# A change to a kernel

A Trainium2 kernel in raw Bass for eight cores. Each change is traced through the code before it is run; then its result is given, and at the end why.

## The inputs

From the reference program:

~~~python
kernel_name = 'mk_seq_preln_d1_jaxref_1024_3f6bd9'
def setup_inputs(seed: int = 0):
    np.random.seed(seed)
    _w = jnp.asarray
    def _L0_attn_setup():
        import jax, jax.numpy as jnp
        import numpy as np
        import math
        DK = 1024
        key = jax.random.key(seed)
        k1, k2 = jax.random.split(key)
        x = jax.random.normal(k1, (4, 2048, 1024), dtype=jnp.float32)
        W = jax.random.normal(k2, (1024, 3 * DK), dtype=jnp.float32) * (1.0 / math.sqrt(1024))
        b = jnp.zeros((3 * DK,), dtype=jnp.float32)
        return {'x': x, 'W': W, 'b': b}
    _L0_attn_in = _L0_attn_setup()
    def _L0_ffn_setup():
        import jax, jax.numpy as jnp
        import numpy as np
        D = 1024
        F = 1024
        E = 8
        K = 2
        B, T = (2, 2048)
        def _moe_forward(x, router_w, w1, w2, shared_gate_up, shared_down, shared_gate_w):
            b, t, d = x.shape
            xf = x.reshape(-1, d)
            n = xf.shape[0]
            logits = xf @ router_w
            probs = jax.nn.softmax(logits, axis=-1)
            topw, topi = jax.lax.top_k(probs, K)
            combine = jnp.zeros((n, E), dtype=probs.dtype).at[jnp.arange(n)[:, None], topi].add(topw)
            h = jax.nn.silu(jnp.einsum('nd,edf->nef', xf, w1))
            ye = jnp.einsum('nef,efd->ned', h, w2)
            routed = jnp.einsum('ne,ned->nd', combine, ye)
            gu = xf @ shared_gate_up
            gate, up = (gu[:, :F], gu[:, F:])
            shared = jax.nn.silu(gate) * up @ shared_down
            shared = jax.nn.sigmoid(xf @ shared_gate_w) * shared
            return (routed + shared).reshape(b, t, d)
        key = jax.random.key(seed)
        ks = jax.random.split(key, 7)
        std = 0.02
        x = jax.random.normal(ks[0], (B, T, D), dtype=jnp.float32)
        router_w = jax.random.normal(ks[1], (D, E), dtype=jnp.float32) * std
        w1 = jax.random.normal(ks[2], (E, D, F), dtype=jnp.float32) * std
        w2 = jax.random.normal(ks[3], (E, F, D), dtype=jnp.float32) * std
        shared_gate_up = jax.random.normal(ks[4], (D, 2 * F), dtype=jnp.float32) * std
        shared_down = jax.random.normal(ks[5], (F, D), dtype=jnp.float32) * std
        shared_gate_w = jax.random.normal(ks[6], (D, 1), dtype=jnp.float32) * std
        return {'x': x, 'router_w': router_w, 'w1': w1, 'w2': w2, 'shared_gate_up': shared_gate_up, 'shared_down': shared_down, 'shared_gate_w': shared_gate_w}
    _L0_ffn_in = _L0_ffn_setup()
    _d = {
        "L0_attn_x": _L0_attn_in["x"],
        "L0_attn_W": _L0_attn_in["W"],
        "L0_attn_b": _L0_attn_in["b"],
        "L0_ffn_router_w": _L0_ffn_in["router_w"],
        "L0_ffn_w1": _L0_ffn_in["w1"],
        "L0_ffn_w2": _L0_ffn_in["w2"],
        "L0_ffn_shared_gate_up": _L0_ffn_in["shared_gate_up"],
        "L0_ffn_shared_down": _L0_ffn_in["shared_down"],
        "L0_ffn_shared_gate_w": _L0_ffn_in["shared_gate_w"],
    }
    _x0 = _d["L0_attn_x"]
    _d["L0_attn_x"] = jax.random.normal(jax.random.fold_in(jax.random.key(seed), 1), (2, 8192, 1024), dtype=_x0.dtype)
    del _x0
    return _d
~~~

## The kernel

This version passes the check below. Parts that the changes do not touch are left out, as marked.

~~~python
import numpy as np
import concourse.bass as bass
import concourse.mybir as mybir
from concourse.bass_utils import run_bass_kernel_spmd
F32 = mybir.dt.float32
BF16 = mybir.dt.bfloat16
U32 = mybir.dt.uint32
AF = mybir.ActivationFunctionType
ALU = mybir.AluOpType
AX = mybir.AxisListType
D = 1024
NT = 16
NKB = 8
SEQ = 8192
NEG_BIG = -9.0e15
EPS = 1e-5
# ... lines 17 to 22 stand in the diff
TILE_OF = [(s % STREAMS) * (NS // STREAMS) + s // STREAMS for s in range(NS)]
UNITS = [(kb, t) for kb in range(NKB) for t in range(2 * kb, NT)]
NU = len(UNITS)
FIRST = {kb: UNITS.index((kb, 2 * kb)) for kb in range(NKB)}
LAST = {kb: UNITS.index((kb, NT - 1)) for kb in range(NKB)}
PROJECT_AT = {1: 1, 3: 2, 4: 3, 5: 4, 7: 5, 8: 6, 9: 7}
FILLERS = {73: [(0, 0)], 74: [(0, 1), (0, 2)], 75: [(1, 0)], 76: [(1, 1)], 77: [(1, 2)], 78: [(2, 0), (2, 1)], 79: [(2, 2)]}
def halves(x):
    kb, t = UNITS[x]
# ... lines 32 to 36 left out
    def wait_ge(self, sem, value):
        if value > self.seen.get(id(sem), 0):
            self.seen[id(sem)] = value
            self.e.wait_ge(sem, value)
class Job:
    def __init__(self, name, row, key, xn, xt):
        self.name, self.row, self.key, self.xn, self.xt = name, row, key, xn, xt
        self.next = None
        self.load_no = self.stats_no = self.norm_no = self.turn_no = None
def build_program():
# ... lines 47 to 70 left out
    O = [at(f"O{t}", 1024, F32, 4096 * t) for t in range(NT)]
    QT = at("QT", 8 * 2048, BF16, 65536)
    XT = [at("XT0", 8192, BF16, 98304), at("XT1", 8192, BF16, 131072)]
    XN = [at("XN0", 8192, BF16, 114688), at("XN1", 8192, BF16, 147456)]
    M = at("M", 8192, BF16, 163840)
    WV = at("WV", 8192, BF16, 163840)
    xr = at("xr", 1024, F32, 188416)
    P = [at(f"P{i}", 1024, BF16, 192512 + 2048 * i) for i in range(NP)]
    PT = [at(f"PT{i}", 1024, BF16, 200704 + 2048 * i) for i in range(3)]
    mask = at("mask", 512, BF16, 206848)
    bvr = at("bvr", 512, BF16, 207872)
    sel = [at(f"sel{i}", 128, BF16, 208896 + 256 * i) for i in range(2)]
    small_at = [209408]
# ... lines 84 to 89 stand in the diff
    def small(name, cols, dty=F32):
        nbytes = (cols * (2 if dty == BF16 else 4) + 31) // 32 * 32
        t = at(name, cols, dty, small_at[0])
        small_at[0] += nbytes
        return t
    WQT = at("WQT", 8192, BF16, 0)
    WKT = at("WKT", 8192, BF16, 16384)
    bvs = at("bvs", 512, F32, 204800)
    HB = at("HB", 8 * 2048, BF16, 98304)
# ... lines 99 to 109 left out
    WGU.append(WGU[3])
    SG = [at(f"SG{i}", 512, BF16, 204800 + 1024 * i) for i in range(2)]
    eps = small("eps", 1)
    ones = small("ones", 128, BF16)
    bqk_sb = small("bqk_sb", 16)
    bqk_bf = small("bqk_bf", 16, BF16)
    bb = small("bb", 8)
    bb_bf = small("bb_bf", 8, BF16)
    u_sb = small("u_sb", 8)
# ... lines 119 to 128 stand in the diff
    lb = small("lb", 4)
    ebias = small("ebias", 4)
    corr = small("corr", 4)
    lsum = small("lsum", 4)
    invl = small("invl", 2)
    rwg = small("rwg", 72, BF16)
    const = small("const", 145)
    iota8, io16, lt8 = const[:, 0:8], const[:, 8:24], const[:, 24:88]
    tile_of, pcol, trash, tokid = const[:, 88:127], const[:, 127:128], const[:, 128:129], const[:, 129:145]
# ... lines 138 to 167 left out
    po = [psum("po0"), psum("po1")]
    bank = [sp[0][:, 0:512], sp[0][:, 512:1024], sp[1][:, 0:512], sp[1][:, 512:1024],
            po[0][:, 0:512], po[0][:, 512:1024], po[1][:, 0:512], po[1][:, 512:1024]]
    ring = bank[4:8]
    ring_bf = [v.bitcast(BF16) for v in ring]
    S = nc.alloc_semaphore
    def many(name, k):
        return [S(f"{name}{i}") for i in range(k)]
    d_bqk, d_mask, d_const, d_rw, d_bv = S("d_bqk"), S("d_mask"), S("d_const"), S("d_rw"), S("d_bv")
# ... lines 177 to 183 stand in the diff
    d_cast = S("d_cast")
    d_rows = many("d_rows", 3)
    d_xg = many("d_xg", 3)
    d_sum = many("d_sum", 3)
    s_m, s_uw = S("s_m"), S("s_uw")
    s_pj, s_sq, s_qk, s_av = S("s_pj"), S("s_sqm"), S("s_qk"), S("s_av")
    s_wv, s_lg, s_gu, s_dp = S("s_wv"), S("s_lg"), S("s_gu"), S("s_dp")
    s_rk, s_tx, s_g1, s_th, s_g2 = S("s_rk"), S("s_tx"), S("s_g1"), S("s_th"), S("s_g2")
    s_tn, s_pt, s_at, s_xf = S("s_tn"), S("s_pt"), S("s_at"), S("s_xf")
    v_const, v_sel, v_bv, v_bqk = S("v_const"), S("v_sel"), S("v_bv"), S("v_bqk")
    v_m, v_uw, v_st, v_mv, v_nb = S("v_m"), S("v_uw"), S("v_st"), S("v_mv"), S("v_nb")
    v_qt, v_sq, v_mk, v_mx, v_nm, v_o = S("v_qt"), S("v_sq"), S("v_mk"), S("v_mx"), S("v_nm"), S("v_o")
# ... lines 196 to 202 stand in the diff
    xn_at = lambda z, j: XN[z][:, j * 1024:(j + 1) * 1024]
    xt_at = lambda z, j: XT[z][:].rearrange("p (h d n) -> p h d n", h=2, d=8)[:, j // 4, :,
                                                                             (j % 4) * 128:(j % 4) * 128 + 128]
    xo_at = lambda t: XT[1][:, (t // 2 % 4) * 2048:(t // 2 % 4) * 2048 + 2048].rearrange(
        "p (d n) -> p d n", d=8)[:, :, (t % 2) * 128:(t % 2) * 128 + 128]
    qt_cols = lambda t: QT[:].rearrange("p (d n) -> p d n", d=8)[:, :, t * 128:t * 128 + 128]
    kv, own = {}, {}
    for j in range(8):
        kv[0, j] = Job(("kv", 0, j), j * 128, ("O", 8 + j), xn_at(0, j), xt_at(0, j))
    own_keys = [("x", 0), ("x", 1)] + [("O", t) for t in range(8, 16)] + [("x", 0), ("x", 1), ("O", 15), ("O", 14)]
    for t in range(2, 16):
        own[t] = Job(("own", t), (t // 2) * 1024 + (t % 2) * 512, own_keys[t - 2], xn_at(1, (t - 2) % 8), xo_at(t))
# ... lines 215 to 235 stand in the diff
            if i < len(jobs):
                out_.append(("stats", jobs[i]))
            if 0 <= i - 1 < len(jobs):
                out_.append(("norm", jobs[i - 1]))
            if 0 <= i - 2 < len(jobs):
                out_.append(("turn", jobs[i - 2]))
        return out_
    START = in_steps([kv[0, j] for j in range(4)])
    MORE = in_steps([kv[0, j] for j in range(4, 8)] + [own[2], own[3]])
    RETIRE = {}
    for t in range(NT):
        x0 = 15 + t if t < 2 else UNITS.index((t // 2, t)) + 3
# ... lines 248 to 250 left out
        RETIRE.setdefault(x0 + 3, []).append(("xf", t))
        RETIRE.setdefault(x0 + 4, []).append(("c", t))
        RETIRE.setdefault(x0 + 5, []).append(("d", t))
    NX = max(RETIRE) + 1
    for x in RETIRE:
        RETIRE[x].sort(key=lambda v: ("d", "c", "xf", "b", "at", "a").index(v[0]))
    NORMS = {x: [] for x in range(NX)}
    first_steps = in_steps([own[t] for t in range(4, NT)])
    last_steps = in_steps([kv[1, j] for j in range(8)])
    for x in range(NU):
        kb = UNITS[x][0]
        if kb == 0:
            n = -(-len(first_steps) // max(1, 8 - x)) if first_steps else 0
            NORMS[x] += first_steps[:n]
            first_steps = first_steps[n:]
            if x >= 8:
                n = -(-len(last_steps) // max(1, 15 - x))
                NORMS[x] += last_steps[:n]
                last_steps = last_steps[n:]
        elif kb < NKB - 1:
            f, l = FIRST[kb], LAST[kb]
            if x == f + 1:
                steps = in_steps([kv[kb + 1, j] for j in range(8)])
            if x > f:
                end = l if l - f <= 3 else l - 1
# ... lines 276 to 281 stand in the diff
    loads = {}
    retire_stats, retire_norm, p_no, ring_no = {}, {}, {}, {}
    def count_steps(steps):
        for what, jb in steps:
            if what == "stats":
                jb.stats_no = counts["stats"]
                counts["stats"] += 1
            elif what == "norm":
                jb.norm_no = counts["norm"]
                counts["norm"] += 1
    def count_turn(jb):
        jb.turn_no = counts["turn"]
        counts["turn"] += 1
        ring_no["tn", jb.name] = len(ring_no)
    def count_project(p):
        for d2 in range(8):
            ring_no["pj", p, d2] = len(ring_no)
        ring_no["sq", p] = len(ring_no)
    count_steps(START)
    count_steps(MORE)
    for what, jb in START:
        if what == "turn":
            count_turn(jb)
    for what, jb in MORE:
        if what == "turn":
            count_turn(jb)
            if jb is kv[0, 4]:
# ... lines 309 to 314 stand in the diff
            ring_no["pt", x - 1] = len(ring_no)
        if 0 <= x - 2 < NU:
            for h in range(2):
                ring_no["av", x - 2, h] = len(ring_no)
        if x < NU:
            p_no["soft", x] = len(p_no)
        for what, t in RETIRE.get(x, []):
            if what == "a":
                p_no["a", t] = len(p_no)
            elif what == "b":
                for h in range(2):
                    ring_no["wv", t, h] = len(ring_no)
                retire_stats[t], retire_norm[t] = counts["stats"], counts["norm"]
                counts["stats"] += 1
                counts["norm"] += 1
            else:
# ... lines 331 to 339 stand in the diff
        jb.load_no = loads[jb.key] = loads.get(jb.key, 0) + 1
    norm_of_stats = {jb.stats_no: jb.norm_no for jb in [*kv.values(), *own.values()]}
    norm_of_stats |= {retire_stats[t]: retire_norm[t] for t in range(NT)}
    p_users = list(p_no)
    ring_users = list(ring_no)
    def normed(jb):
# ... lines 346 to 351 stand in the diff
        return s_av, 2 * LAST[kb] + 2
    def projected(p):
        return s_sq, p + 1
    def pt_done(x):
        return v_pt, x + 1
    def at_done(t):
        return a_at, t + 1
    def xf_done(t):
        return v_xf, t + 1
# ... lines 361 to 365 left out
    def ring_emptied(n):
# ... lines 367 to 372 left out
        if kind in ("av", "wv"):
            return {"av": v_o, "wv": v_r}[kind], 2 * i + ring_users[n][2] + 1
        if kind == "tn":
            return turned((kv if i[0] == "kv" else own)[i[1:] if i[0] == "kv" else i[1]])
        if kind in ("lg", "rk"):
            return v_rt, RT * i + {"lg": 1, "rk": 16}[kind]
        return {"sq": v_sq, "pt": v_pt, "at": a_at, "xf": v_xf}[kind], i + 1
# ... lines 380 to 385 left out
    def co(x):
        return x - FIRST[1] + 1
    def previous(x):
        kb, t = UNITS[x]
        return UNITS.index((kb - 1, t))
    last_of_tile = [UNITS.index((t // 2, t)) for t in range(NT)]
    def sync_program(e):
        w = Once(e)
        def load(jb):
            e.dma_start(out=stage[jb.key][:], in_=xkv[jb.row:jb.row + 128, :]).then_inc(d_stage[jb.key], 16)
        def load_next(jb):
            if jb.next is not None:
                w.wait_ge(*normed(jb))
                load(jb.next)
        def load_xr(t):
            row = (t // 2) * 1024 + (t % 2) * 512
            if t > 0:
                w.wait_ge(v_r, 2 * t)
            e.dma_start(out=xr[:], in_=xkv[row:row + 128, :]).then_inc(d_xr, 16)
        e.dma_start(out=bqk_sb[:], in_=bqk).then_inc(d_bqk, 16)
        for j in range(4):
            load(kv[0, j])
# ... lines 408 to 411 left out
        for j in range(4, 8):
            load(kv[0, j])
        load(own[2])
        load(own[3])
        w.wait_ge(v_const, 3)
        for i in range(4):
            e.dma_start(out=bvs[32 * i:32 * i + 1, :], in_=bvh[:, (i % 2) * 512:(i % 2) * 512 + 512]).then_inc(d_bv, 16)
        w.wait_ge(v_const, 5)
        e.dma_start(out=xs_rows.rearrange("(e r) c -> e r c", e=8)[:, 0, :], in_=XF[0][0:8, :]).then_inc(d_bv, 16)
        for what, jb in START + MORE:
            if what == "norm":
                load_next(jb)
        for x in range(NX):
            if PROJECT_AT.get(x) == 7:
                load_xr(0)
# ... lines 427 to 442 stand in the diff
        e.wait_ge(d_out, 16 * NT)
    def pool_program(e):
        w = Once(e)
        def load_gu(fc):
            e.dma_start(out=WGU[fc][:], in_=wguh[fc]).then_inc(d_gu[fc if fc < 7 else 3], 16)
        last_row = e.to_reg(1023)
        def cast_piece(n):
            ex, c = n // 8, n % 8
            src, dst = (w1p, wb1) if c < 4 else (w2p, wb2)
            c = c % 4 * 2048
            e.dma_start(out=dst[ex * 128:ex * 128 + 128, c:c + 2048], in_=src[ex][:, c:c + 2048]).then_inc(d_cast, 16)
        def scatter_rows(t):
            w.wait_ge(v_rt, RT * (t + 1))
            w.wait_ge(a_xn, retire_norm[t] + 1)
# ... lines 457 to 487 left out
        for x in range(NX):
            if PROJECT_AT.get(x) == 7:
                w.wait_ge(*projected(7))
                e.dma_start(out=WV[:], in_=wvh).then_inc(d_wv, 16)
            if x - 2 == LAST[6]:
# ... lines 493 to 495 left out
            for what, t in RETIRE.get(x, []):
                if what == "d":
# ... lines 498 to 504 left out
        w.wait_ge(*normed(kv[7, 6]))
        w.wait_ge(*normed(kv[7, 7]))
        w.wait_ge(v_r, 2 * NT)
        for n in range(len(p_users) - NP, len(p_users)):
            w.wait_ge(*p_read(n))
        e.dma_start(out=DW[:], in_=dwh).then_inc(d_dw, 16)
# ... lines 511 to 530 left out
        w.wait_ge(d_out, 16 * NT)
# ... lines 532 to 541 left out
        for s in range(NS - 3, NS):
            e.wait_ge(d_sum[s % 3], 16 * (s // 3 + 1))
    def vector_program(e):
        w = Once(e)
        def stats(buf, n, sem, value):
            z = n % 4
            w.wait_ge(sem, value)
            w.wait_ge(*stats_free(n))
            e.bn_stats(out=st[z][:, 0:6], in_=buf[:, 0:512])
# ... lines 551 to 567 stand in the diff
                i = ring_no["pj", p, d2] % 4
                w.wait_ge(s_pj, 8 * p + d2 + 1)
                e.tensor_scalar(out=QT[:, d2 * 2048 + p * 256:d2 * 2048 + p * 256 + 256], in0=ring[i][:, 0:256],
                                scalar1=u_sb[:, d2:d2 + 1], scalar2=None, op0=ALU.add).then_inc(v_qt, 1)
            w.wait_ge(s_sq, p + 1)
            w.wait_ge(v_uw, 3)
            e.tensor_scalar(out=s_q[:, 2 * p:2 * p + 2], in0=ring[ring_no["sq", p] % 4][:, 0:2], scalar1=b0[:], scalar2=None,
                            op0=ALU.add).then_inc(v_sq, 1)
        def softmax(x):
            kb, t = UNITS[x]
# ... lines 578 to 598 left out
        def turned_p(x):
# ... lines 600 to 605 left out
            e.tensor_copy(PT[x % 3][:, 0:n], ring_bf[ring_no["pt", x] % 4][:, 0:n]).then_inc(v_pt, 1)
        def turned_xf(t):
            w.wait_ge(s_xf, t + 1)
            w.wait_ge(s_wv, 2 * t + 2)
            e.tensor_copy(qt_cols(t), ring_bf[ring_no["xf", t] % 4].rearrange("p (d n) -> p d n", d=8)).then_inc(v_xf, 1)
        def av(x):
            kb, t = UNITS[x]
            z = x % 4
            for h in range(2):
                i = ring_no["av", x, h] % 4
                w.wait_ge(s_av, 2 * x + h + 1)
                dst = O[t][:, h * 512:h * 512 + 512]
                if kb == 0:
                    w.wait_ge(s_uw, 3)
                    if t >= 8:
                        users = [jb for jb in [*kv.values(), *own.values()] if jb.key == ("O", t)]
                        for jb in users:
                            w.wait_ge(*normed(jb))
                    e.tensor_copy(dst, ring[i]).then_inc(v_o, 1)
                else:
                    w.wait_ge(a_co, co(x))
                    w.wait_ge(v_o, 2 * previous(x) + h + 1)
                    e.scalar_tensor_tensor(out=dst, in0=dst, scalar=corr[:, z:z + 1], in1=ring[i],
                                           op0=ALU.mult, op1=ALU.add).then_inc(v_o, 1)
# ... lines 630 to 632 left out
                w.wait_ge(a_ab, t - 1)
            e.reciprocal(invl[:, t % 2:t % 2 + 1], den[:, t:t + 1]).then_inc(v_iv, 1)
        def retire_b(t):
            for h in range(2):
                i = ring_no["wv", t, h] % 4
                dst = O[t][:, h * 512:h * 512 + 512]
                w.wait_ge(s_wv, 2 * t + h + 1)
                w.wait_ge(d_xr, 16 * (t + 1))
                w.wait_ge(a_ab, t + 1)
# ... lines 642 to 648 stand in the diff
            row = XF[t % 3][:].bitcast(F32)
            w.wait_ge(s_lg, t + 1)
            if t > 1:
                w.wait_ge(v_rt, RT * (t - 1))
            e.tensor_copy(lg[i][:], ring[ring_no["lg", t] % 4][:, 0:9]).then_inc(v_rt, 1)
            w.wait_ge(v_rt, k + 1)
            e.max(m8[i][:], lg[i][:, 0:8]).then_inc(v_rt, 1)
            w.wait_ge(v_rt, k + 2)
            e.tensor_scalar(out=rsm[i][:, 0:1], in0=m8[i][:, 0:1], scalar1=-1.0, scalar2=None,
                            op0=ALU.mult).then_inc(v_rt, 1)
# ... lines 659 to 676 left out
            e.tensor_scalar(out=row[:, 513:515], in0=e3[i][:, 0:2], scalar1=rsm[i][:, 2:3], scalar2=None,
                            op0=ALU.mult).then_inc(v_rt, 1)
# ... lines 679 to 685 left out
        def retire_d(t):
# ... lines 687 to 691 left out
            counted = ring[ring_no["rk", t] % 4]
# ... lines 693 to 695 left out
            e.tensor_tensor(out=picked[i][:].rearrange("p (k e) -> p k e", k=2),
                            in0=oh[i][:].rearrange("p (k e) -> p k e", k=2),
                            in1=pos[i][:].unsqueeze(1).to_broadcast([128, 2, 8]), op=ALU.mult).then_inc(v_rt, 1)
# ... lines 699 to 701 left out
            e.scalar_tensor_tensor(out=places[:, 2 * t:2 * t + 2], in0=ixf[i][:], scalar=float(PLACES), in1=rank[i][:],
                                   op0=ALU.mult, op1=ALU.add).then_inc(v_rt, 1)
        def tables():
# ... lines 705 to 718 left out
            e.tensor_tensor(out=b1_[:, 0:64].rearrange("p (e k) -> p e k", e=8),
                            in0=n_tiles[:].unsqueeze(1).to_broadcast([128, 8, 8]),
                            in1=lt8.rearrange("p (e k) -> p e k", e=8), op=ALU.mult).then_inc(v_tab, 1)
# ... lines 722 to 733 left out
            e.tensor_scalar(out=widx[:, 0:3], in0=es[:, 0:3], scalar1=128.0, scalar2=pcol, op0=ALU.mult,
                            op1=ALU.add).then_inc(v_tab, 1)
            e.tensor_scalar(out=tmp2[:, 3:NS], in0=es[:, 3:NS], scalar1=128.0, scalar2=pcol, op0=ALU.mult,
                            op1=ALU.add).then_inc(v_tab, 1)
            w.wait_ge(v_tab, 11)
            e.scalar_tensor_tensor(out=widx[:, 3:NS], in0=same[:, 3:NS], scalar=65536.0, in1=tmp2[:, 3:NS],
                                   op0=ALU.mult, op1=ALU.add).then_inc(v_tab, 1)
            e.tensor_tensor(out=se(b0_), in0=by_e(iota8), in1=by_s(es[:]), op=ALU.is_equal).then_inc(v_tab, 1)
            w.wait_ge(v_tab, 13)
            e.tensor_tensor(out=se(b1_), in0=se(b0_), in1=by_e(tile0[:]), op=ALU.mult).then_inc(v_tab, 1)
# ... lines 744 to 746 left out
            e.tensor_tensor(out=se(b1_), in0=se(b0_), in1=by_e(run[:]), op=ALU.mult).then_inc(v_tab, 1)
# ... lines 748 to 750 left out
            e.tensor_scalar(out=row_of[:], in0=of_tile[:], scalar1=128.0, scalar2=pcol, op0=ALU.mult,
# ... lines 752 to 759 left out
            e.scalar_tensor_tensor(out=xidx[:], in0=es[:], scalar=float(PLACES), in1=row_of[:], op0=ALU.mult,
                                   op1=ALU.add).then_inc(v_tab, 1)
        def row_facts(s):
            g = XG[s % 3][:].bitcast(F32)
            w.wait_ge(d_xg[s % 3], 16 * (s // 3 + 1))
            e.scalar_tensor_tensor(out=tmp2[:, 2 * s:2 * s + 1], in0=g[:, 515:516], scalar=es[:, s:s + 1], in1=g[:, 513:514],
                                   op0=ALU.is_equal, op1=ALU.mult)
            e.scalar_tensor_tensor(out=tmp2[:, 2 * s + 1:2 * s + 2], in0=g[:, 512:513], scalar=trash, in1=valid[:, s:s + 1],
                                   op0=ALU.subtract, op1=ALU.mult).then_inc(v_rf, 1)
# ... lines 769 to 782 left out
        def gate_up(fc, g):
# ... lines 784 to 789 left out
            e.tensor_tensor(out=HB[:, fc * 2048 + g * 512:fc * 2048 + g * 512 + 512], in0=SG[n % 2][:],
                            in1=sp[n % 2][:, 512:1024], op=ALU.mult).then_inc(v_hb, 1)
# ... lines 792 to 804 left out
        e.tensor_tensor(out=bb[:], in0=bqk_sb[:, 0:8], in1=bqk_sb[:, 8:16], op=ALU.mult).then_inc(v_bqk, 1)
        w.wait_ge(v_bqk, 2)
        e.tensor_copy(bb_bf[:], bb[:]).then_inc(v_bqk, 1)
        norm_steps(START)
        for b in range(0, 8, 2):
            w.wait_ge(s_m, b + 1)
            e.tensor_scalar(out=M[:, b * 1024:b * 1024 + 512], in0=bank[b], scalar1=1.0 / 32.0, scalar2=None,
                            op0=ALU.mult).then_inc(v_m, 1)
        for b in range(0, 8, 2):
            w.wait_ge(s_m, 8 + b + 1)
            e.tensor_scalar(out=M[:, b * 1024 + 512:b * 1024 + 1024], in0=bank[b % 4], scalar1=1.0 / 32.0, scalar2=None,
                            op0=ALU.mult).then_inc(v_m, 1)
# ... lines 817 to 821 left out
        e.tensor_scalar(out=u_sb[:], in0=bank[0][:, 0:8], scalar1=1.0 / 32.0, scalar2=None, op0=ALU.mult).then_inc(v_uw, 1)
        e.tensor_scalar(out=w_bf[:], in0=bank[1][:, 0:8], scalar1=1.0 / 32.0, scalar2=None, op0=ALU.mult).then_inc(v_uw, 1)
        w.wait_ge(s_uw, 3)
        e.tensor_scalar(out=b0[:], in0=bank[2][:, 0:1], scalar1=1.0 / 32.0, scalar2=None, op0=ALU.mult).then_inc(v_uw, 1)
        norm_steps(MORE[:6])
        project(0)
        norm_steps(MORE[6:])
        for x in range(NX):
            if x < NU:
# ... lines 831 to 833 left out
            if 0 <= x - 1 < NU:
                turned_p(x - 1)
            if 0 <= x - 2 < NU:
                av(x - 2)
            for what, t in RETIRE.get(x, []):
                if what != "at":
                    {"a": retire_a, "b": retire_b, "xf": turned_xf, "c": retire_c, "d": retire_d}[what](t)
            for fc, g in FILLERS.get(x, []):
                gate_up(fc, g)
            norm_steps(NORMS[x])
        tables()
        for n in range(sum(map(len, FILLERS.values())), 32):
            gate_up(*gu_order[n])
# ... lines 847 to 852 stand in the diff
                for s in range(2):
                    row_facts(s)
                    turned_x(s)
        for s in range(NS):
            if s + 2 < NS:
                row_facts(s + 2)
            turned_h(s)
            if s + 2 < NS:
                turned_x(s + 2)
    def scalar_program(e):
        w = Once(e)
        def norm(buf, dst, n, no, sem, value):
            z = n % 4
            w.wait_ge(v_mv, n + 1)
            w.wait_ge(v_const, 1)
# ... lines 868 to 876 stand in the diff
                    continue
                kind, b = jb.name[0], jb.name[1]
                gone = (v_const, 1)
                if kind == "own" and b >= 10:
                    gone = (s_tn, own[b - 8].turn_no + 1)
                elif kind == "kv" and b == 1:
                    gone = (s_tn, own[jb.name[2] + (10 if jb.name[2] < 6 else 2)].turn_no + 1)
# ... lines 884 to 893 stand in the diff
                    w.wait_ge(*projected(b // 2 - 4))
                if kind == "kv" and b == 1:
                    w.wait_ge(*projected(7))
                if kind == "kv" and b > 1:
                    w.wait_ge(*block_done(b - 2))
                    if jb.name[2] >= 4:
                        w.wait_ge(*normed(kv[b, 2]))
                        w.wait_ge(*normed(kv[b, 3]))
                e.activation(out=jb.xt, in_=ring_bf[ring_no["tn", jb.name] % 4].rearrange("p (d n) -> p d n", d=8),
                             func=AF.Identity).then_inc(a_tn, 1)
        def turned_at(t):
            w.wait_ge(s_at, t + 1)
            w.wait_ge(s_qk, last_of_tile[t] + 1)
            e.activation(out=qt_cols(t), in_=ring_bf[ring_no["at", t] % 4].rearrange("p (d n) -> p d n", d=8),
                         func=AF.Identity).then_inc(a_at, 1)
        def project(p):
            w.wait_ge(v_uw, 1)
            for d2 in range(1, 8, 2):
                i = ring_no["pj", p, d2] % 4
                w.wait_ge(s_pj, 8 * p + d2 + 1)
                e.activation(out=QT[:, d2 * 2048 + p * 256:d2 * 2048 + p * 256 + 256], in_=ring[i][:, 0:256],
                             func=AF.Identity, bias=u_sb[:, d2:d2 + 1]).then_inc(a_qt, 1)
        def softmax(x):
            kb, t = UNITS[x]
# ... lines 918 to 922 left out
            e.activation(out=ebias[:, z:z + 1], in_=new, func=AF.Identity, bias=s_q[:, t:t + 1]).then_inc(a_eb, 1)
# ... lines 924 to 927 left out
            e.activation(out=P[p_no["soft", x] % NP][:, 0:n], in_=sp[j][:, 0:n], func=AF.Exp, bias=ebias[:, z:z + 1],
                         accum_out=lsum[:, z:z + 1]).then_inc(a_ex, 1)
            if kb > 0:
                w.wait_ge(v_o, 2 * (x - 4) + 2)
                e.activation(out=corr[:, z:z + 1], in_=old, func=AF.Exp, scale=-1.0, bias=new).then_inc(a_co, 1)
# ... lines 933 to 935 left out
                e.activation(out=den[:, t:t + 1], in_=den[:, t:t + 1], func=AF.Identity, scale=corr[:, z:z + 1],
                             bias=lsum[:, z:z + 1]).then_inc(a_dn, 1)
            else:
                w.wait_ge(a_ex, x + 1)
                e.activation(out=den[:, t:t + 1], in_=lsum[:, z:z + 1], func=AF.Identity).then_inc(a_dn, 1)
        def retire_a(t):
# ... lines 942 to 944 left out
            e.activation(out=P[p_no["a", t] % NP][:], in_=O[t][:], func=AF.Identity,
                         scale=invl[:, t % 2:t % 2 + 1]).then_inc(a_ab, 1)
        def retire_b(t):
            norm(O[t], xf_rows[t % 3], retire_stats[t], retire_norm[t], *rows_scattered(t))
        def retire_c(t):
            i = t % 2
            w.wait_ge(v_rt, RT * t + 3)
            e.activation(out=pe8[i][:], in_=lg[i][:, 0:8], func=AF.Exp, bias=rsm[i][:, 0:1], accum_out=rsm[i][:, 1:2])
            e.activation(out=e3[i][:, 0:2], in_=m8[i][:, 0:2], func=AF.Exp, bias=rsm[i][:, 0:1])
            e.activation(out=e3[i][:, 2:3], in_=lg[i][:, 8:9], func=AF.Exp, scale=-1.0).then_inc(a_rt, 1)
        def gate(fc, g):
            n = gu_no[fc, g]
            w.wait_ge(s_gu, 2 * n + 1)
            if n >= 2:
                w.wait_ge(v_hb, n - 1)
            w.wait_ge(s_av, 2 * NU)
            w.wait_ge(*pt_done(NU - 1))
            e.activation(out=SG[n % 2][:], in_=sp[n % 2][:, 0:512], func=AF.Silu).then_inc(a_sg, 1)
        norm_steps(START)
        for b in range(1, 8, 2):
# ... lines 965 to 980 stand in the diff
                project(PROJECT_AT[x])
            for what, t in RETIRE.get(x, []):
                if what in ("a", "at", "b", "c"):
                    {"a": retire_a, "at": turned_at, "b": retire_b, "c": retire_c}[what](t)
# ... lines 985 to 991 stand in the diff
        for s in range(NS + 1):
            if s < NS:
                for h in range(2):
                    w.wait_ge(s_g1, 2 * s + h + 1)
                    if s >= 2:
                        w.wait_ge(s_th, s - 1)
                    e.activation(out=HS[s % 2][:, h * 512:h * 512 + 512], in_=bank[h], func=AF.Silu).then_inc(a_h, 1)
            if s >= 1:
# ... lines 1000 to 1003 left out
                e.activation(out=YB[(s - 1) % 3][:], in_=po[(s - 1) % 2][:], func=AF.Identity,
                             scale=coef[:, s - 1:s]).then_inc(a_y, 1)
    def tensor_program(e):
        w = Once(e)
        def project(p):
            if p == 0:
                jobs = [kv[0, 0], kv[0, 4]]
# ... lines 1011 to 1013 left out
            else:
                jobs = [own[2 * p], own[2 * p + 1]]
# ... lines 1016 to 1020 left out
            w.wait_ge(*turned(jobs[0]))
            w.wait_ge(*turned(jobs[1]))
            for d2 in range(8):
                n = ring_no["pj", p, d2]
# ... lines 1025 to 1029 left out
            n = ring_no["sq", p]
            w.wait_ge(*ring_emptied(n - 4))
            w.wait_ge(v_uw, 2)
            for a in range(2):
                for d in range(8):
                    mm = e.matmul(ring[n % 4][:, a:a + 1], lhs(d, a), w_bf[:, d:d + 1], start=(d == 0), stop=(d == 7))
            mm.then_inc(s_sq, 1)
        def turn(n, rows, k, done):
            w.wait_ge(d_const, 32)
            w.wait_ge(*ring_emptied(n - 4))
# ... lines 1040 to 1050 stand in the diff
        def turn_at(t):
            w.wait_ge(a_ab, t + 1)
            turn(ring_no["at", t], P[p_no["a", t] % NP], 8, s_at)
        def turn_xf(t):
            w.wait_ge(a_xn, retire_norm[t] + 1)
            turn(ring_no["xf", t], xf_rows[t % 3], 8, s_xf)
        def qk(x):
            kb, t = UNITS[x]
            j = x % 2
            if x == 0:
                w.wait_ge(v_uw, 3)
            elif x == 1:
# ... lines 1063 to 1067 left out
            for h in range(halves(x)):
                for i in range(4):
                    w.wait_ge(*turned(kv[kb, h * 4 + i]))
# ... lines 1071 to 1074 left out
        def av(x):
            kb, t = UNITS[x]
            nch = 4 * halves(x)
            w.wait_ge(*pt_done(x))
            for i in range(nch):
                w.wait_ge(*normed(kv[kb, i]))
            for h in range(2):
                n = ring_no["av", x, h]
# ... lines 1083 to 1088 left out
        def retire_b(t):
            w.wait_ge(*at_done(t))
            w.wait_ge(d_wv, 16)
            w.wait_ge(v_bv, 2)
            w.wait_ge(v_sel, 6)
            for h in range(2):
                n = ring_no["wv", t, h]
# ... lines 1096 to 1100 left out
        def retire_c(t):
            w.wait_ge(*xf_done(t))
            w.wait_ge(d_rw, 16)
            n = ring_no["lg", t]
# ... lines 1105 to 1109 left out
        def retire_d(t):
            w.wait_ge(v_rt, RT * t + 7)
            w.wait_ge(d_const, 32)
            n = ring_no["rk", t]
# ... lines 1114 to 1155 left out
        def gate_up(fc, g):
            n = gu_no[fc, g]
            w.wait_ge(d_gu[fc if fc < 7 else 3], 32 if fc == 7 else 16)
            if n < 2:
                w.wait_ge(a_ex, NU - 1 + n)
# ... lines 1161 to 1173 left out
                mm = e.matmul(bank[b], WQT[:, c * 1024 + b * 128:c * 1024 + b * 128 + 128],
                              WKT[:, c * 1024:c * 1024 + 512], start=(c == 0), stop=(c == 7))
                if c == 7:
                    mm.then_inc(s_m, 1)
        for b in range(8):
            w.wait_ge(a_m if b % 2 else v_m, b // 2 + 1 if b < 4 else b // 2 + 3)
            for c in range(8):
                w.wait_ge(d_wk[c], 16)
                mm = e.matmul(bank[b % 4], WQT[:, c * 1024 + b * 128:c * 1024 + b * 128 + 128],
# ... lines 1183 to 1189 stand in the diff
        w.wait_ge(v_const, 2)
        for o, W_, s0 in ((0, WKT, 0), (1, WQT, 8)):
            for d in range(8):
                for c in range(8):
                    mm = e.matmul(bank[o][:, d:d + 1], W_[:, c * 1024 + d * 128:c * 1024 + d * 128 + 128],
                                  bqk_bf[:, s0 + c:s0 + c + 1], start=(c == 0), stop=(c == 7))
            mm.then_inc(s_uw, 1)
# ... lines 1197 to 1208 stand in the diff
                turn_p(x - 1)
            if 0 <= x - 2 < NU:
                av(x - 2)
            for what, t in RETIRE.get(x, []):
                if what != "a":
# ... lines 1214 to 1220 stand in the diff
            w.wait_ge(*ring_emptied(n))
        w.wait_ge(d_dw, 16)
        for t in range(NT):
            j = t % 2
            if t >= 2:
                w.wait_ge(v_y, t - 1)
            for fc in range(8):
                w.wait_ge(v_hb, gu_no[fc, t // 4] + 1)
            for fc in range(8):
# ... lines 1230 to 1265 left out
def _mask_for(c):
# ... lines 1267 to 1269 left out
    for n, s in enumerate(_tiles(c)):
        if s == c:
            m[:, n * 128:(n + 1) * 128] = np.where(j <= i, 0.0, NEG_BIG)
        elif s > c:
# ... lines 1274 to 1317 left out
~~~

## The check

Each version is built for the chip and then run in the instruction-level simulator with its race detector on. The run must end, and the outputs must be finite and agree with the reference within bounds. A version can fail by a data race, a semaphore race, a deadlock, NaN or inf, wrong values, a read of memory that it has not written, or a refusal by the build. The simulator fills memory that was never written with NaN and refuses most reads of bytes that still belong to an earlier tile.

## Change 1, to the kernel above

~~~diff
--- before.py
+++ after.py
@@ -17,6 +17,7 @@
 NP = 4
 NS = 39
 TX_AT = 11
+SPILL = 6
 CASTS = 52
 STREAMS = 3
 PLACES = 2048
@@ -84,6 +85,8 @@
     stage = {("x", i): at(f"xs{i}", 1024, F32, 180224 + 4096 * i) for i in range(2)}
     for t in range(8, 16):
         stage["O", t] = O[t]
+    for t in range(SPILL):
+        stage["S", t] = O[t]
     for z in range(2):
         for i in range(2):
             stage["Y%d" % z, i] = at(f"Y{z}{i}", 1024, F32, (98304, 131072)[z] + 8192 + 4096 * i)
@@ -119,10 +122,11 @@
     w_bf = small("w_bf", 8, BF16)
     b0 = small("b0", 1)
     st = [small(f"st{i}", 12) for i in range(4)]
-    mvr = [small(f"mvr{i}", 5) for i in range(4)]
+    mvr = [small(f"mvr{i}", 6) for i in range(4)]
     mv = [v[:, 0:2] for v in mvr]
     rs = [v[:, 2:4] for v in mvr]
     nb = [v[:, 4:5] for v in mvr]
+    shift = [v[:, 5:6] for v in mvr]
     s_q = small("s_q", NT)
     nm = small("nm", NT * 2)
     den = small("den", NT)
@@ -177,7 +181,7 @@
     d_w = many("d_wqk", 8)
     d_wk = many("d_wkh", 8)
     d_stage = {key: S("st_%s%d" % key) for key in stage}
-    d_xr, d_wv, d_dw, d_out = S("d_xr"), S("d_wv"), S("d_dw"), S("d_out")
+    d_xr, d_wv, d_dw, d_out, d_spill, d_back = S("d_xr"), S("d_wv"), S("d_dw"), S("d_out"), S("d_spill"), S("d_back")
     d_gu = many("d_gu", 7)
     d_w1 = many("d_w1", STREAMS)
     d_w2 = many("d_w2", STREAMS)
@@ -196,7 +200,7 @@
     v_iv, v_r, v_rt, v_hb, v_y = S("v_iv"), S("v_r"), S("v_rt"), S("v_hb"), S("v_y")
     v_pt, v_xf = S("v_pt"), S("v_xf")
     v_tab, v_tx, v_th, v_rf, v_cf = S("v_tab"), S("v_tx"), S("v_th"), S("v_rf"), S("v_cf")
-    a_tn, a_at = S("a_tn"), S("a_at")
+    a_tn, a_at, a_sh = S("a_tn"), S("a_at"), S("a_sh")
     a_m, a_qt, a_ln, a_rs, a_xn = S("a_m"), S("a_qt"), S("a_ln"), S("a_rs"), S("a_xn")
     a_eb, a_ex, a_co, a_dn = S("a_eb"), S("a_ex"), S("a_co"), S("a_dn")
     a_ab, a_rt, a_sg, a_h, a_y = S("a_ab"), S("a_rt"), S("a_sg"), S("a_h"), S("a_y")
@@ -215,21 +219,31 @@
     keys1 = [("x", 0), ("x", 1), ("O", 15), ("O", 14), ("x", 0), ("x", 1), ("x", 0), ("x", 1)]
     for kb in range(1, NKB):
         z = kb % 2
-        keys = [("x", 0), ("x", 1), ("Y%d" % z, 0), ("Y%d" % z, 1), ("x", 0), ("x", 1), ("x", 0), ("x", 1)]
+        keys = keys1
+        if kb > 1:
+            keys = [("x", 0), ("x", 1), ("Y%d" % z, 0), ("Y%d" % z, 1), ("x", 0), ("x", 1), ("x", 0), ("x", 1)]
+        if kb > 2:
+            keys[4:8] = [("S", i) for i in range(4)]
+        if kb > 3:
+            keys[2:4] = [("S", 4), ("S", 5)]
         for j in range(8):
-            kv[kb, j] = Job(("kv", kb, j), kb * 1024 + j * 128, (keys1 if kb == 1 else keys)[j], xn_at(z, j), xt_at(z, j))
+            kv[kb, j] = Job(("kv", kb, j), kb * 1024 + j * 128, keys[j], xn_at(z, j), xt_at(z, j))
     for chain in ([own[2], own[12], kv[1, 0], kv[1, 4], kv[1, 6]], [own[3], own[13], kv[1, 1], kv[1, 5], kv[1, 7]],
                   [kv[0, 7], own[11], own[14], kv[1, 2]], [kv[0, 6], own[10], own[15], kv[1, 3]],
                   *[[kv[0, j], own[j + 4]] for j in range(6)]):
         for p, q in zip(chain, chain[1:]):
             p.next = q
-    for kb in range(1, NKB - 1):
-        for i in range(2):
-            kv[kb, 6 + i].next = kv[kb + 1, i]
-    for kb in range(2, NKB):
-        for i in range(2):
-            kv[kb, i].next = kv[kb, 4 + i]
-            kv[kb, 4 + i].next = kv[kb, 6 + i]
+    for i in range(2):
+        kv[1, 6 + i].next = kv[2, i]
+        kv[2, i].next = kv[2, 4 + i]
+        kv[2, 4 + i].next = kv[2, 6 + i]
+        kv[2, 6 + i].next = kv[3, i]
+        kv[3, i].next = kv[4, i]
+    for i in range(4):
+        kv[3, 4 + i].next = kv[4, 4 + i]
+    for kb in range(4, NKB - 1):
+        for j in range(8):
+            kv[kb, j].next = kv[kb + 1, j]
     def in_steps(jobs):
         out_ = []
         for i in range(len(jobs) + 2):
@@ -276,6 +290,12 @@
                 n = -(-len(steps) // max(1, end + 1 - x))
                 NORMS[x] += steps[:n]
                 steps = steps[n:]
+    def turns_of(steps):
+        return [jb for what, jb in steps if what == "turn"]
+    def turns_early(x):
+        return turns_of(NORMS[x - 1]) if 0 < x and x - 1 not in LAST.values() else []
+    def turns_late(x):
+        return turns_of(NORMS[x]) if x in LAST.values() else []
     RT = 19
     TAB = 23
     counts = {"stats": 0, "norm": 0, "turn": 0}
@@ -309,6 +329,8 @@
                 count_project(0)
     gu_order = []
     for x in range(NX):
+        for jb in turns_early(x):
+            count_turn(jb)
         if x in PROJECT_AT:
             count_project(PROJECT_AT[x])
         if 0 <= x - 1 < NU:
@@ -331,9 +353,8 @@
                 ring_no[{"c": "lg", "d": "rk"}.get(what, what), t] = len(ring_no)
         gu_order += FILLERS.get(x, [])
         count_steps(NORMS[x])
-        for what, jb in NORMS[x]:
-            if what == "turn":
-                count_turn(jb)
+        for jb in turns_late(x):
+            count_turn(jb)
     gu_order += [(fc, g) for fc in range(8) for g in range(4) if (fc, g) not in gu_order]
     gu_no = {v: n for n, v in enumerate(gu_order)}
     for jb in sorted([*kv.values(), *own.values()], key=lambda jb: jb.stats_no):
@@ -346,6 +367,8 @@
         return a_xn, jb.norm_no + 1
     def turned(jb):
         return a_tn, jb.turn_no + 1
+    def spilled(n):
+        return d_spill, 16 * n
     def stats_free(n):
         return a_xn, norm_of_stats[n - 4] + 1 if n >= 4 else 0
     def block_done(kb):
@@ -427,16 +450,31 @@
             for what, t in RETIRE.get(x, []):
                 if what == "b" and t + 1 < NT:
                     load_xr(t + 1)
-            if x < NU and 1 <= UNITS[x][0] < NKB - 1 and x == FIRST[UNITS[x][0]] + 1:
-                kb = UNITS[x][0]
-                for i in (2, 3):
-                    if kb >= 3:
-                        w.wait_ge(*normed(kv[kb - 1, i]))
+                elif what == "xf" and t < SPILL:
+                    w.wait_ge(v_r, 2 * t + 2)
+                    e.dma_start(out=out[t * 128:(t + 1) * 128, :], in_=O[t][:]).then_inc(d_spill, 16)
+            for kb in (1, 2):
+                if x == FIRST[kb] + 1:
                     w.wait_ge(*block_done(kb - 1))
-                    load(kv[kb + 1, i])
+                    for i in (2, 3):
+                        load(kv[kb + 1, i])
+            if x == FIRST[2]:
+                for i in range(4):
+                    w.wait_ge(*spilled(4))
+                    w.wait_ge(a_xn, retire_norm[i] + 1)
+                    load(kv[3, 4 + i])
+            if x == FIRST[3]:
+                for i in range(2):
+                    w.wait_ge(*spilled(6))
+                    w.wait_ge(a_xn, retire_norm[4 + i] + 1)
+                    load(kv[4, 2 + i])
             for what, jb in NORMS[x]:
                 if what == "norm":
                     load_next(jb)
+        for t in range(SPILL):
+            w.wait_ge(*spilled(SPILL))
+            w.wait_ge(*normed(kv[7, t + 4 if t < 4 else t - 2]))
+            e.dma_start(out=O[t][:], in_=out[t * 128:(t + 1) * 128, :]).then_inc(d_back, 16)
         for t in range(NT):
             w.wait_ge(v_y, t + 1)
             e.dma_start(out=out[t * 128:(t + 1) * 128, :], in_=O[t][:]).then_inc(d_out, 16)
@@ -551,17 +589,12 @@
             e.bn_stats(out=st[z][:, 6:12], in_=buf[:, 512:1024]).then_inc(v_st, 1)
             w.wait_ge(v_st, n + 1)
             e.bn_aggr(out=mv[z], in_=st[z][:]).then_inc(v_mv, 1)
-        def minus_mean(n, no):
-            z = n % 4
-            w.wait_ge(a_rs, no + 1)
-            e.tensor_scalar(out=nb[z], in0=mv[z][:, 0:1], scalar1=rs[z][:, 1:2], scalar2=-1.0,
-                            op0=ALU.mult, op1=ALU.mult).then_inc(v_nb, 1)
+            w.wait_ge(v_mv, n + 1)
+            e.tensor_scalar(out=nb[z], in0=mv[z][:, 0:1], scalar1=-1.0, scalar2=None, op0=ALU.mult).then_inc(v_nb, 1)
         def norm_steps(steps):
             for what, jb in steps:
                 if what == "stats":
                     stats(stage[jb.key], jb.stats_no, d_stage[jb.key], 16 * jb.load_no)
-                elif what == "norm":
-                    minus_mean(jb.stats_no, jb.norm_no)
         def project(p):
             w.wait_ge(v_uw, 1)
             for d2 in range(0, 8, 2):
@@ -642,7 +675,6 @@
                 e.tensor_tensor(out=dst, in0=ring[i], in1=xr[:, h * 512:h * 512 + 512], op=ALU.add).then_inc(v_r, 1)
             n = retire_stats[t]
             stats(O[t], n, v_r, 2 * t + 2)
-            minus_mean(n, retire_norm[t])
         def retire_c(t):
             i = t % 2
             k = RT * t
@@ -847,6 +879,8 @@
         for t in range(NT):
             w.wait_ge(s_dp, t + 1)
             w.wait_ge(v_rt, RT * t + 11)
+            if t < SPILL:
+                w.wait_ge(d_back, 16 * SPILL)
             e.scalar_tensor_tensor(out=O[t][:], in0=po[t % 2][:], scalar=g_sb[:, t:t + 1], in1=O[t][:],
                                    op0=ALU.mult, op1=ALU.add).then_inc(v_y, 1)
             if t == TX_AT:
@@ -868,9 +902,12 @@
             e.activation(out=rs[z][:, 0:1], in_=mv[z][:, 1:2], func=AF.Ln, bias=eps[:]).then_inc(a_ln, 1)
             w.wait_ge(a_ln, no + 1)
             e.activation(out=rs[z][:, 1:2], in_=rs[z][:, 0:1], func=AF.Exp, scale=-0.5).then_inc(a_rs, 1)
-            w.wait_ge(v_nb, no + 1)
+            w.wait_ge(v_nb, n + 1)
+            w.wait_ge(a_rs, no + 1)
+            e.activation(out=shift[z], in_=nb[z], func=AF.Identity, scale=rs[z][:, 1:2]).then_inc(a_sh, 1)
+            w.wait_ge(a_sh, no + 1)
             w.wait_ge(sem, value)
-            e.activation(out=dst, in_=buf[:], func=AF.Identity, scale=rs[z][:, 1:2], bias=nb[z]).then_inc(a_xn, 1)
+            e.activation(out=dst, in_=buf[:], func=AF.Identity, scale=rs[z][:, 1:2], bias=shift[z]).then_inc(a_xn, 1)
         def norm_steps(steps):
             for what, jb in steps:
                 if what != "norm":
@@ -884,10 +921,8 @@
                 elif kind == "kv" and b > 1:
                     gone = block_done(b - 2)
                 norm(stage[jb.key], jb.xn, jb.stats_no, jb.norm_no, *gone)
-        def turned_rows(steps):
-            for what, jb in steps:
-                if what != "turn":
-                    continue
+        def turned_rows(jobs):
+            for jb in jobs:
                 kind, b = jb.name[0], jb.name[1]
                 w.wait_ge(s_tn, jb.turn_no + 1)
                 if kind == "own" and b // 2 > 4:
@@ -965,16 +1000,17 @@
             w.wait_ge(s_m, b + 1)
             e.activation(out=M[:, b * 1024:b * 1024 + 512], in_=bank[b], func=AF.Identity, scale=1.0 / 32.0).then_inc(a_m, 1)
         for b in range(1, 8, 2):
-            turned_rows(START[b // 2 * 3:b // 2 * 3 + 3])
+            turned_rows(turns_of(START[b // 2 * 3:b // 2 * 3 + 3]))
             w.wait_ge(s_m, 8 + b + 1)
             e.activation(out=M[:, b * 1024 + 512:b * 1024 + 1024], in_=bank[b % 4], func=AF.Identity,
                          scale=1.0 / 32.0).then_inc(a_m, 1)
         norm_steps(MORE[:6])
-        turned_rows(MORE[:6])
+        turned_rows(turns_of(MORE[:6]))
         project(0)
         norm_steps(MORE[6:])
-        turned_rows(MORE[6:])
+        turned_rows(turns_of(MORE[6:]))
         for x in range(NX):
+            turned_rows(turns_early(x))
             if x < NU:
                 softmax(x)
             if x in PROJECT_AT:
@@ -985,7 +1021,7 @@
             for fc, g in FILLERS.get(x, []):
                 gate(fc, g)
             norm_steps(NORMS[x])
-            turned_rows(NORMS[x])
+            turned_rows(turns_late(x))
         for n in range(sum(map(len, FILLERS.values())), 32):
             gate(*gu_order[n])
         w.wait_ge(s_dp, NT)
@@ -1040,11 +1076,10 @@
             for c in range(k):
                 mm = e.transpose(ring_bf[n % 4][:, c * 128:c * 128 + 128], rows[:, c * 128:c * 128 + 128], ident)
             mm.then_inc(done, 1)
-        def turn_rows(steps):
-            for what, jb in steps:
-                if what == "turn":
-                    w.wait_ge(*normed(jb))
-                    turn(ring_no["tn", jb.name], jb.xn, 8, s_tn)
+        def turn_rows(jobs):
+            for jb in jobs:
+                w.wait_ge(*normed(jb))
+                turn(ring_no["tn", jb.name], jb.xn, 8, s_tn)
         def turn_p(x):
             w.wait_ge(a_ex, x + 1)
             turn(ring_no["pt", x], P[p_no["soft", x] % NP], 4 * halves(x), s_pt)
@@ -1183,7 +1218,7 @@
                               WKT[:, c * 1024 + 512:c * 1024 + 1024], start=(c == 0), stop=(c == 7))
             mm.then_inc(s_m, 1)
             if b % 2:
-                turn_rows(START[b // 2 * 3:b // 2 * 3 + 3])
+                turn_rows(turns_of(START[b // 2 * 3:b // 2 * 3 + 3]))
         w.wait_ge(v_m, 8)
         w.wait_ge(a_m, 7)
         w.wait_ge(v_bqk, 3)
@@ -1197,12 +1232,13 @@
         for c in range(8):
             mm = e.matmul(bank[2][:, 0:1], ones[:], bb_bf[:, c:c + 1], start=(c == 0), stop=(c == 7))
         mm.then_inc(s_uw, 1)
-        turn_rows(MORE[:6])
+        turn_rows(turns_of(MORE[:6]))
         project(0)
-        turn_rows(MORE[6:])
+        turn_rows(turns_of(MORE[6:]))
         for x in range(NX):
             if x < NU:
                 qk(x)
+            turn_rows(turns_early(x))
             if x in PROJECT_AT:
                 project(PROJECT_AT[x])
             if 0 <= x - 1 < NU:
@@ -1214,7 +1250,7 @@
                     {"at": turn_at, "b": retire_b, "xf": turn_xf, "c": retire_c, "d": retire_d}[what](t)
             for fc, g in FILLERS.get(x, []):
                 gate_up(fc, g)
-            turn_rows(NORMS[x])
+            turn_rows(turns_late(x))
         for n in range(sum(map(len, FILLERS.values())), 32):
             gate_up(*gu_order[n])
         for n in range(len(ring_users) - 4, len(ring_users)):
~~~

### Trace

1. Hunks in order.
 - `SPILL = 6`; `stage["S", t] = O[t]` for t 0..5, so six new `st_S*` semaphores.
 - `mvr` grows from 5 to 6 columns, with `shift` as column 5.
 - New semaphores `d_spill`, `d_back`, `a_sh`.
 - kv stage keys and `.next` chains are rebuilt for kb ≥ 2.
 - `turns_early` and `turns_late` move most turns to the next x, in the counts and in the tensor and scalar programs.
 - Sync gains spills, loads into S stages and the reload; the Y loads shrink to kb 1 and 2.
 - Vector loses `minus_mean` and writes `-mean` in `stats`; scalar forms `shift`.
 - Vector waits `d_back` before the final sum of t < 6.

2. Space and operands. `small` rounds to 32 bytes: 5 columns gave 20→32 and 6 give 24→32, so no address moves. Printed semaphores come to about 125 plus 9, under the 256 on the core, of which some are reserved. The new activation has input `nb[z]` and per-partition `scale=rs[z][:, 1:2]`, the form `retire_a` already uses. The new `tensor_scalar` with `scalar2=None` matches other lines.

3. Norm arithmetic. `nb` = -mean; `shift` = Identity(nb * rstd) = -mean*rstd, the value `nb` used to hold. `nb` is read after `w.wait_ge(v_nb, n + 1)`, and `v_nb` now rises in `stats` order, so index n (not `no`) is right. `rs` column 1 is covered by `a_rs, no + 1`, and `shift` by `a_sh, no + 1`. On vector, the read of `mv` follows `w.wait_ge(v_mv, n + 1)`, which matters because the Trainium skill says the Vector engine's drain does not make a same-engine read-after-write safe.

4. Slot reuse, z = n % 4. Could stats n+4 overwrite `nb[z]` early? `w.wait_ge(*stats_free(n))` waits for `a_xn` of the norm of n-4, which comes after its reads of `nb`, `rs` and `shift`. Scalar writes `shift[z]` again only after `v_nb`, which lies behind that same wait.

5. Removed vector wait `a_rs`. Might another vector write have leaned on it? Printed writes carry their own: `den`/`invl` uses `a_ab`, O in `retire_b` uses `a_ab, t + 1`, `m8`/`lg` use `v_rt`, `av` uses `a_co` and `normed`. Some softmax lines are left out. The printed ones show no dependence.

6. Unit numbers. FIRST = 0,16,30,42,52,60,66,70; LAST = 15,29,41,51,59,65,69,71. The offsets between "a" and "xf" are not all printed, but `x0 + 3` for "xf" is: t=0..5 fall at x = 18,19,22,23,36,37.

7. Spill. At xf(t), sync waits `v_r, 2*t+2`, after both halves of `O[t]` are written, and copies to `out`. At x=30, `spilled(4)` = 64. Could a fifth spill feed that count? It is issued at x=36, behind the wait in the same program, so 64 means all four landed. At x=42, `spilled(6)` = 96, all six. Neither wait has two ways to be met.

8. Overwriting `O[0..5]`. Readers of the finished `O[t]`: the spill (waited), bn_stats, and the retire norm. `a_xn, retire_norm[i] + 1` follows that norm, which followed `v_mv` of its stats. `retire_a` read O before `a_ab`, hence before `v_r`. `av` no longer writes these tiles, since t=5 ends with unit 31. WQT and WKT lie in O[0..7] but belong to the opening phase.

9. Chains and keys.
 - x0: kv[1,6], [2,0], [2,4], [2,6], [3,0], [4,0], [5,0]… each next has the same key.
 - S0..S3: kv[3,4+i] loaded by hand at x=30, then kv[4,4+i], … kv[7,4+i].
 - S4, S5: kv[4,2], kv[4,3] by hand at x=42, then chained.
 - Y0 serves kv[2,2..3] and Y1 kv[3,2..3], once each.
 `load_no` counts per key by `stats_no`, which is this order: kv[3,4] waits 16, kv[4,4] 32, kv[7,4] 80. Every chained load waits `normed` of its predecessor, so no two are in flight on one semaphore. Every kv job has a load.

10. Y regions. Y0/Y1 sit in the upper half of XT0/XT1. Loads at x=17 and 31 wait `block_done(0)` and `block_done(1)`. Turned j ≥ 4 still waits `normed(kv[b, 2])` and `[b, 3]` before writing there. The removed `normed(kv[kb-1, i])` wait guarded Y reuse from kb=3 on, which no longer occurs.

11. Turn order. Counting does turns_early, project, pt, av, retire, turns_late; tensor does qk, turns_early, project, turn_p, av, retire, fillers, turns_late. The ring order agrees. Scalar takes the same jobs in the same order, so `turn_no` matches `a_tn`.

12. Are turns early enough? Own steps per x are 5,5,5,5,4,4,4,4; turn k sits at index 5+3k up to k=9, then 34, 35. Project 4 at x=5 needs own[8] (NORMS[3]) and own[9] (index 20, NORMS[4] → early(5)), placed before project. Project 6 at x=8 needs own[13] (index 32, NORMS[7] → early(8)), also before. Project 7 at x=9 uses early(8). kv[1] steps take 4,4,4,3,3,3,3 at x=8..14, so the last turn is early(15), ahead of qk(16). For kb=6 the last steps are at x=69, a LAST, hence late and ahead of qk(70). For kb=5, NORMS[64] turns at early(65).

13. Buffer reuse under later turns. own[15] norm (x=7) waits the turn of own[7], early(3). kv[1,0] norm (x=8) waits the turn of own[10], early(5). kv[1,0] turned at early(10) waits `projected(7)`, issued at x=9. No cycle among these.

14. Deadlock at early x. Scalar waits `s_tn` before softmax(x); tensor issues qk(x) first, whose sp slot was freed by softmax(x-2). Part of qk's waits is left out. The turn's `ring_emptied(n - 4)` names users from iteration x-1 (av→`v_o`, at→`a_at`, lg/rk→`v_rt`) or earlier turns in the same group, emptied by scalar. `block_done(b-2)` needs av at FIRST[b-1]+1, while the first such turn is no earlier than the next x. Sync at x=30 and 42 waits only on events of earlier x.

15. Reload. It waits `spilled(6)`, then `normed(kv[7, 4..7])` for t=0..3 and kv[7,2], kv[7,3] for t=4,5: the last users of those S slots. Thus the DRAM read follows the landed write and the SBUF write follows the last read. Vector waits `d_back` 96, all six, before the first sum. The final store of those `out` rows follows `v_y`, hence the reload. Pool waits for `d_out` after that in the printed tail.

16. Pool's `normed(kv[7, 6])`/`[7, 7]` wait once named the x stage's last users, now kv[7,0] and [7,1]; the larger `a_xn` count covers them. That closes the overlay question for DW.

17. Weighing. No fault appears in the printed lines. The riskiest access is the S load over `O[t]`, closed by `w.wait_ge(*spilled(4))` with `a_xn, retire_norm[i] + 1`, and later by `d_back`. What remains is the left-out qk and softmax waits. A pass is forecast.

Verdict before the run: it passes the check (chance of passing: 86 in 100).

### Result

The version passed the check. It also gave the right result on a Trainium2 chip.

## Why change 1 passed

A near version failed with a semaphore race:

~~~text
SemaphoreRace: SP (I-312) waits for semaphore $145 d_spill >= 80, which can be met by SP (I-302) (incremented it to 80) and also by SP (I-305) (incremented it to 96): on hardware the wait may pass after either.
~~~

From that version to this one:

~~~diff
--- before.py
+++ after.py
@@ -368,6 +368,6 @@
     def turned(jb):
         return a_tn, jb.turn_no + 1
-    def spilled(t):
-        return d_spill, 16 * (t + 1)
+    def spilled(n):
+        return d_spill, 16 * n
     def stats_free(n):
         return a_xn, norm_of_stats[n - 4] + 1 if n >= 4 else 0
@@ -461,10 +461,10 @@
             if x == FIRST[2]:
                 for i in range(4):
-                    w.wait_ge(*spilled(i))
+                    w.wait_ge(*spilled(4))
                     w.wait_ge(a_xn, retire_norm[i] + 1)
                     load(kv[3, 4 + i])
             if x == FIRST[3]:
                 for i in range(2):
-                    w.wait_ge(*spilled(4 + i))
+                    w.wait_ge(*spilled(6))
                     w.wait_ge(a_xn, retire_norm[4 + i] + 1)
                     load(kv[4, 2 + i])
@@ -473,5 +473,5 @@
                     load_next(jb)
         for t in range(SPILL):
-            w.wait_ge(*spilled(t))
+            w.wait_ge(*spilled(SPILL))
             w.wait_ge(*normed(kv[7, t + 4 if t < 4 else t - 2]))
             e.dma_start(out=O[t][:], in_=out[t * 128:(t + 1) * 128, :]).then_inc(d_back, 16)
~~~

The easiest place to break is the sharing of `d_spill`. Six spill DMAs count on it, and the S loads then overwrite the tiles being spilled.

In the near version `spilled(t)` was `16 * (t + 1)`. At `x == FIRST[3]` (42) the first wait was therefore `d_spill >= 80`, although the spills of t=4 and t=5 had both been issued, at x=36 and x=37. The message says 80 can be met by I-302, which took the semaphore to 80, or by I-305, which took it to 96. They are the spills of t=4 and t=5: only the six spills raise `d_spill`, and the first four lie behind the wait for 64 at x=30.

The rule is the Trainium skill's DMA page: two DMAs in flight on one semaphore can fill each other's count, because the engines of one DMA finish independently. The wait for 80 then does not prove that the spill of `O[4]` has completed before `load(kv[4, 2])`. The near version on a chip is not run.

The passing version waits only for whole totals. `w.wait_ge(*spilled(4))` is 64 at x=30, when exactly four spills are issued, and `w.wait_ge(*spilled(6))` is 96 at x=42, when all six are. The fifth spill sits behind the 64 wait in the same sync program, so neither count can be met early.

The trace in hindsight. The forecast was right. Steps 6 and 7 decided it: step 6 counted the issue points (18, 19, 22, 23, then 36, 37), and step 7 asked whether a fifth spill could feed 64.

Step 14 is false in part. It says the turn's ring wait "names users from iteration x-1 (av→`v_o`, at→`a_at`, lg/rk→`v_rt`) or earlier turns". At x=10 the first early turn, `kv[1, 0]`, follows two av users and one pt user, so `n - 4` is `sq` of project 7, emptied through `v_sq`. That project belongs to x=9, so no cycle follows.

Step 1 is loose where it says that the keys and chains are rebuilt for kb ≥ 2: the keys and `.next` links of kb=2 come out as before, and only those from kb=3 on change.

Steps 5 and 14 leaned on left-out softmax and qk lines. The pass settles those doubts for this run. The message does not explain why the near version's waits of 16 to 48 at x=30 were not the ones reported.

To carry over. When several DMAs in one program share a completion semaphore and may still be in flight at a wait, check there that its value equals 16 times the number of DMAs issued by then, or that each further DMA issued by then is ordered after the completion of the counted ones; otherwise a smaller value can be filled by a later DMA.
